# A change to a kernel

A Trainium2 kernel in raw Bass. Each change is traced through the code before it is run; then its result is given, and at the end why.

## The inputs

From the reference program:

~~~python
kernel_name = 'mk_seq_postln_d2_jaxref_r4_2c34e3'
~~~

The reference program's inputs, by name, type and shape:

~~~text
L0_attn_X: float32 [4, 1024, 256]
L0_attn_W_Q: float32 [8, 256, 32]
L0_attn_W_K: float32 [8, 256, 32]
L0_attn_W_V: float32 [8, 256, 32]
L0_attn_W_G: float32 [256, 256]
L0_attn_W_O: float32 [256, 256]
L0_attn_gn_weight: float32 [256]
L0_attn_gn_bias: float32 [256]
L0_ffn_w1_w: float32 [1024, 256]
L0_ffn_w1_s: float32 [1024]
L0_ffn_w2_w: float32 [1024, 256]
L0_ffn_w2_s: float32 [1024]
L0_ffn_h1_w: float32 [1024, 1024]
L0_ffn_h1_s: float32 [1024]
L0_ffn_h2_w: float32 [1024, 1024]
L0_ffn_h2_s: float32 [1024]
L0_ffn_w3_w: float32 [256, 1024]
L0_ffn_w3_s: float32 [256]
L1_attn_W_k: float32 [256, 256]
L1_attn_W_v: float32 [256, 256]
L1_attn_W_q: float32 [256, 256]
L1_ffn_W_r: float32 [256, 256]
L1_ffn_W_k: float32 [256, 256]
L1_ffn_W_v: float32 [256, 256]
L1_ffn_mu_r: float32 [256]
L1_ffn_mu_k: float32 [256]
~~~

## The kernel

This version passes the check below. Parts that the changes do not touch are left out, as marked.

~~~python
from contextlib import ExitStack
import concourse.bass as bass
from concourse import mybir
F32 = mybir.dt.float32
F32R = mybir.dt.float32r
I32 = mybir.dt.int32
ALU = mybir.AluOpType
ACT = mybir.ActivationFunctionType
AX_X = mybir.AxisListType.X
P = 128
BATCH, LENGTH, DIM = 4, 1024, 256
HEADS, HEAD = 8, 32
GROUPS, PER_GROUP = 2, 4
# ... lines 14 to 30 left out
class Steps:
    def __init__(self, eng, sem, per_chunk):
        self.eng, self.sem, self.per_chunk = eng, sem, per_chunk
    def begin(self, c):
        self.c, self.k = c, 0
    def done(self, ins):
        ins.then_inc(self.sem, 1)
        self.k += 1
# ... lines 39 to 42 left out
def build(nc, xT_d, x_d, rope_d, causal_d, ident_d, decay_d, wa_d, wo_d, gnw_d, gnb_d,
# ... lines 44 to 46 left out
    def sb(ctx, name, shape, dtype=F32):
        return ctx.enter_context(nc.sbuf_tensor(name, shape, dtype))
    def sem(ctx, name):
        return ctx.enter_context(nc.semaphore(name))
    with top:
        bank = [top.enter_context(nc.psum_tensor(f"bank{n}", [P, 512], F32)) for n in range(8)]
        ident = sb(top, "ident", [P, P])
        inv_pow = sb(top, "inv_pow", [P, 2 * HEADS])
# ... lines 55 to 82 left out
        def row_stats(steps, r, rows):
            for b in rows:
                ins = nc.vector.bn_stats(out=stats[:, b, :], in_=r[:, b, :])
            steps.done(ins)
        def layernorm(dve, steps, r, mv, rstd, ve_ready, rstd_ready, c, done_sem, meanwhile=None,
                      have_stats=False):
            if not have_stats:
                steps.wait()
                row_stats(steps, r, range(BATCH))
            steps.wait()
            nc.vector.tensor_tensor(mv[:, :, 0], stats[:, :, 1], stats[:, :, 4], ALU.add)
            nc.vector.tensor_tensor(spread[:], stats[:, :, 1], stats[:, :, 4], ALU.subtract)
            steps.done(nc.vector.tensor_tensor(mv[:, :, 1], stats[:, :, 2], stats[:, :, 5], ALU.add))
            steps.wait()
            nc.vector.tensor_scalar(mv[:, :, 0], mv[:, :, 0], 0.5, None, ALU.mult)
            nc.vector.tensor_tensor(spread[:], spread[:], spread[:], ALU.mult)
            steps.done(nc.vector.tensor_scalar(mv[:, :, 1], mv[:, :, 1], 1.0 / DIM, EPS, ALU.mult, ALU.add))
            steps.wait()
            nc.vector.scalar_tensor_tensor(out=mv[:, :, 1], in0=spread[:], scalar=0.25, in1=mv[:, :, 1],
                                           op0=ALU.mult, op1=ALU.add).then_inc(ve_ready, 1)
# ... lines 103 to 109 left out
        def moments(steps, r, mv, ve_ready):
            steps.wait()
            row_stats(steps, r, range(BATCH))
            steps.wait()
            nc.vector.tensor_tensor(mv[:, :, 0], stats[:, :, 1], stats[:, :, 4], ALU.add)
            nc.vector.tensor_tensor(spread[:], stats[:, :, 1], stats[:, :, 4], ALU.subtract)
            steps.done(nc.vector.tensor_tensor(mv[:, :, 1], stats[:, :, 2], stats[:, :, 5], ALU.add))
            steps.wait()
            nc.vector.tensor_scalar(mv[:, :, 0], mv[:, :, 0], -0.5, None, ALU.mult)
            nc.vector.tensor_tensor(spread[:], spread[:], spread[:], ALU.mult)
            steps.done(nc.vector.tensor_scalar(mv[:, :, 1], mv[:, :, 1], 1.0 / DIM, EPS, ALU.mult, ALU.add))
            steps.wait()
            nc.vector.scalar_tensor_tensor(out=mv[:, :, 1], in0=spread[:], scalar=0.25, in1=mv[:, :, 1],
                                           op0=ALU.mult, op1=ALU.add).then_inc(ve_ready, 1)
        def inverse_root(steps, x, y, z):
            steps.wait()
            steps.done(nc.vector.tensor_scalar(y.bitcast(I32), x.bitcast(I32), 1, None, ALU.arith_shift_right))
            steps.wait()
            steps.done(nc.vector.tensor_scalar(y.bitcast(I32), y.bitcast(I32), -1, 0x5F3759DF, ALU.mult, ALU.add))
            for _ in range(3):
                steps.wait()
                steps.done(nc.vector.tensor_tensor(z, y, y, ALU.mult))
                steps.wait()
                steps.done(nc.vector.scalar_tensor_tensor(out=z, in0=z, scalar=-0.5, in1=x,
                                                          op0=ALU.mult, op1=ALU.mult))
                steps.wait()
                steps.done(nc.vector.scalar_tensor_tensor(out=y, in0=z, scalar=1.5, in1=y,
                                                          op0=ALU.add, op1=ALU.mult))
# ... lines 138 to 141 left out
        with ExitStack() as ctx:
# ... lines 143 to 146 left out
            decay = sb(ctx, "decay", [P, GROUPS, P])
# ... lines 148 to 151 left out
            qk = sb(ctx, "qk", [P, 2, BATCH, 2 * DIM])
            turned = sb(ctx, "turned", [P, 2 * DIM])
            qkT = sb(ctx, "qkT", [P, 2, BATCH, 4, P])
            v = sb(ctx, "v", [P, 2, BATCH, DIM])
            gate = sb(ctx, "gate", [P, 2, BATCH, DIM])
            gate_b = sb(ctx, "gate_b", [P, BATCH, DIM])
            v_mean = sb(ctx, "v_mean", [P, KD, HEADS])
            probs = sb(ctx, "probs", [P, 2, PER_GROUP, 2, GROUPS, P])
# ... lines 160 to 166 stand in the diff
            r1 = (sb(ctx, "r1", [P, BATCH, DIM]), y4)
            look = sb(ctx, "look", [P, PIECE])
            mv1 = sb(ctx, "mv1", [P, BATCH, 2])
            rstd1 = sb(ctx, "rstd1", [P, BATCH])
            shift1 = sb(ctx, "shift1", [P, BATCH])
            const_in = sem(ctx, "const_in")
# ... lines 173 to 177 left out
            v_done = sem(ctx, "v_done")
            gate_done = sem(ctx, "gate_done")
            wv_mean = sem(ctx, "wv_mean")
            wv_done = sem(ctx, "wv_done")
            gw_done = sem(ctx, "gw_done")
            rope_done = sem(ctx, "rope_done")
            turn_done = sem(ctx, "turn_done")
            t_done = sem(ctx, "t_done")
# ... lines 186 to 191 stand in the diff
            var_done = sem(ctx, "var_done")
            rgn_done = sem(ctx, "rgn_done")
            sum_done = sem(ctx, "sum_done")
            state_done = sem(ctx, "state_done")
            ysq_done = sem(ctx, "ysq_done")
            z_done = sem(ctx, "z_done")
# ... lines 198 to 200 left out
            r1_done = sem(ctx, "r1_done")
# ... lines 202 to 218 left out
            def banks_of(n, b):
                return bank[2 * b:2 * b + 2] if isinstance(n, int) and n == 0 else bank[0:2]
# ... lines 221 to 231 left out
            def _(sp):
# ... lines 233 to 246 left out
                sp.dma_start(ident[:], ident_d).then_inc(const_in, 16)
# ... lines 248 to 251 left out
                sp.dma_start(gnw[:], gnw_d.broadcast_to([P, DIM])).then_inc(const_in, 16)
                sp.dma_start(gnb[:], gnb_d.broadcast_to([P, DIM])).then_inc(const_in, 16)
# ... lines 254 to 263 left out
                def body(c, parity, more_x):
# ... lines 265 to 269 left out
                    if not (isinstance(c, int) and c < 2):
                        store(c - 2, parity)
                    if not (isinstance(c, int) and c == 0):
                        sp.wait_ge(r1_done, c * 2)
# ... lines 274 to 281 left out
                for dst, col in ((w1r, COL_W1), (w2r, COL_W2), (w3r, COL_W3)):
                    n = dst.shape[1] * dst.shape[2]
                    sp.dma_start(dst[:].bitcast(F32).rearrange("p k n -> p (k n)"),
                                 ffn_s[:, col:col + n]).then_inc(w123_in, 16)
# ... lines 286 to 288 left out
                sp.dma_start(s3[:], s3_d.broadcast_to([P, DIM])).then_inc(ffn_in, 16)
# ... lines 290 to 299 left out
            def _(pe):
                def project(n, parity, b):
                    if b == 0:
                        pe.wait_ge(xT_in[parity], loaded(n, parity))
                    if not (isinstance(n, int) and n == 0):
                        pe.wait_ge(rope_done, n * BATCH + b)
                        pe.wait_ge(v_done, n * BATCH + b)
                        pe.wait_ge(gate_done, n * BATCH + b)
                    for half in range(2):
                        if isinstance(n, int) and n == 0 and b == 0:
# ... lines 310 to 318 left out
                def turn(n, parity, b):
                    pe.wait_ge(rope_done, n * BATCH + b + 1)
                    if not (isinstance(n, int) and n == 0):
                        pe.wait_ge(probs_done, n * 8)
                    elif b == 0:
                        pe.wait_ge(v_done, BATCH)
                        pe.wait_ge(gate_done, BATCH)
                        pe.wait_ge(rope_done, BATCH)
                    for t in range(4):
                        ins = nc.tensor.transpose(bank[4 + b][:, t * P:t * P + P],
                                                  qk[:, parity, b, t * P:t * P + P], ident[:])
                    ins.then_inc(t_done, 1)
                def scores(c, parity, r):
                    if r == 0:
                        pe.wait_ge(qkT_done, c * BATCH + BATCH)
                    else:
                        pe.wait_ge(probs_done, c * 8 + 4)
                    for b2 in range(2):
                        for g in range(GROUPS):
                            for j in range(PER_GROUP):
                                rows = slice(HEAD * j, HEAD * j + HEAD)
                                col = (b2 * GROUPS + g) * P
                                ins = nc.tensor.matmul(bank[4 + j][:, col:col + P],
# ... lines 342 to 376 stand in the diff
                                                      z[:, b, k * P:k * P + P], ident[:])
                        ins.then_inc(zt_ps, 1)
                def out_product(c):
                    pe.wait_ge(zT_done, c * 2 + 2)
                    for b in range(BATCH):
                        for k in range(KD):
                            ins = nc.tensor.matmul(bank[2 + b // 2][:, (b % 2) * DIM:(b % 2) * DIM + DIM],
# ... lines 384 to 386 left out
                            ins.then_inc(wo_ps, 1)
                def body(c, parity, follow, attend, more, more2):
                    n, other = c + 1, 1 - parity
                    if attend:
                        scores(c, parity, 0)
                    if more:
# ... lines 393 to 400 stand in the diff
                        turn_z(c - 1, attend)
                    if more:
                        project(n, other, 3)
                    if follow:
                        out_product(c - 1)
                    if more:
# ... lines 407 to 417 stand in the diff
                pe.wait_ge(const_in, 16 * N_CONST)
                for b in range(BATCH):
                    turn(0, 0, b)
                schedule1(pe, body)
            @block.scalar
            def _(act):
                def value_gate(n, parity, b):
                    act.wait_ge(proj_done, n * BATCH + b + 1)
                    pb = banks_of(n, b)[1]
                    nc.scalar.copy(v[:, parity, b, :], pb[:, 0:DIM]).then_inc(v_done, 1)
# ... lines 428 to 442 stand in the diff
                        ins = nc.scalar.activation(r1[parity][:, b, :], r1[parity][:, b, :], ACT.Identity,
                                                   scale=rstd1[:, b:b + 1], bias=shift1[:, b:b + 1])
                    ins.then_inc(ln1_done, 1)
                def z_out(c):
                    for k in range(KD):
                        act.wait_ge(zt_ps, c * 2 + k + 1)
                        nc.scalar.copy(zT[:, k, :], bank[2 + k][:]).then_inc(zT_done, 1)
                def turned_out(n, parity, b):
                    act.wait_ge(t_done, n * BATCH + b + 1)
                    nc.scalar.copy(qkT[:, parity, b, :, :], bank[4 + b][:].rearrange("p (t n) -> p t n", t=4)
# ... lines 453 to 455 left out
                def add_low_bits(c):
                    act.wait_ge(low_bits, c + 1)
                    nc.scalar.activation(look[:], look[:].bitcast(I32), ACT.Copy,
                                         accum_out=low_sum[:, bass.ds(c, 1)]).then_inc(low_added, 1)
                def body(c, parity, follow, attend, more, more2):
                    n, other = c + 1, 1 - parity
# ... lines 462 to 469 stand in the diff
                        value_gate(n, other, 2)
                    if follow:
                        z_out(c - 1)
                    if more:
                        value_gate(n, other, 3)
# ... lines 475 to 485 stand in the diff
                            look_load(c + 1)
                    else:
                        normalise(c - 1, other)
                for b in range(BATCH):
                    value_gate(0, 0, b)
                look_load(0)
# ... lines 492 to 496 left out
            def _(pool):
                nc.gpsimd.memset(inv_pow[:], -0.5).then_inc(pow_ready, 1)
                for b in range(BATCH):
                    nc.gpsimd.memset(state[:, b, :, :], 0.0).then_inc(state_done, 1)
                pool.wait_ge(pow_ready, 1)
                pool.wait_ge(state_done, BATCH)
                pool.wait_ge(const_in, 16 * N_CONST)
                def gate_norm(c, parity, h):
                    rows = slice(2 * h, 2 * h + 2)
                    pool.wait_ge(gate_done, c * BATCH + 2 * h + 2)
                    if not (isinstance(c, int) and c == 0):
                        pool.wait_ge(z_done, (c - 1) * 2 + h + 1)
                    nc.gpsimd.tensor_tensor(gate_b[:, rows], gate[:, parity, rows],
                                            gnb[:].unsqueeze(1).broadcast_to([P, 2, DIM]), ALU.mult).then_inc(gw_done, 1)
                    pool.wait_ge(gw_done, c * 4 + 2 * h + 1)
                    nc.gpsimd.tensor_tensor(gate[:, parity, rows], gate[:, parity, rows],
# ... lines 513 to 521 stand in the diff
                def group_root(c, h):
                    rows = slice(2 * h, 2 * h + 2)
                    pool.wait_ge(var_done, c * 2 + h + 1)
                    nc.gpsimd.tensor_tensor(rgn[:, rows].rearrange("p b h -> p (b h)"),
                                            var[:, rows].rearrange("p b h -> p (b h)"),
                                            inv_pow[:, 0:2 * HEADS], ALU.pow).then_inc(rgn_done, 1)
                def root(c):
                    pool.wait_ge(ve1, c + 1)
                    if not (isinstance(c, int) and c == 0):
# ... lines 531 to 534 left out
                def body(c, parity, follow, attend, more, more2):
                    if attend:
                        gate_norm(c, parity, 0)
                    if follow:
                        group_root(c - 1, 1)
                    if attend:
# ... lines 541 to 548 left out
                    if follow:
                        root(c - 1)
                    if attend:
# ... lines 552 to 555 left out
            def _(dve):
                norms = [Steps(dve, gn_steps[h], N_GN) for h in range(2)]
                ln1 = Steps(dve, ln1_steps, N_LN1)
                def centre_values(k):
                    w = wa[:, k, 2 * DIM:3 * DIM].rearrange("p (h e) -> p h e", e=HEAD)
                    nc.vector.tensor_reduce(v_mean[:, k, :], w, AX_X, ALU.add).then_inc(wv_mean, 1)
                    dve.wait_ge(wv_mean, k + 1)
                    nc.vector.scalar_tensor_tensor(out=w, in0=v_mean[:, k, :].unsqueeze(2).broadcast_to([P, HEADS, HEAD]),
                                                   scalar=-1.0 / HEAD, in1=w, op0=ALU.mult,
                                                   op1=ALU.add).then_inc(wv_done, 1)
                def rotate(n, parity, b):
# ... lines 567 to 569 left out
                    pb = banks_of(n, b)
                    raw = pb[0][:].rearrange("p (e two) -> p e two", two=2)
                    sin = rope[:, parity, 1, :].rearrange("p (e two) -> p e two", two=2)
                    tur = turned[:].rearrange("p (e two) -> p e two", two=2)
                    q = qk[:, parity, b, :]
                    nc.vector.tensor_tensor(q, pb[0][:], rope[:, parity, 0, :], ALU.mult)
                    if not (isinstance(n, int) and n == 0 and b == 0):
# ... lines 577 to 580 left out
                    nc.vector.tensor_tensor(q, q, turned[:], ALU.add).then_inc(rope_done, 1)
                def masked(c, r):
                    dve.wait_ge(scores_done, c * 2 + r + 1)
                    for j in range(PER_GROUP):
                        nc.vector.tensor_tensor(
                            probs[:, r, j, :, :, :].rearrange("p b g n -> p (b g) n"),
                            bank[4 + j][:].rearrange("p (x n) -> p x n", n=P),
# ... lines 588 to 594 stand in the diff
                    dve.wait_ge(var_sum, c * 2 + h + 1)
                    nc.vector.tensor_scalar(vflat, vflat, 1.0 / HEAD, EPS, ALU.mult, ALU.add).then_inc(var_done, 1)
                def gated(c, parity, h):
                    steps = norms[h]
# ... lines 599 to 618 stand in the diff
                    if not (isinstance(c, int) and c < 2):
                        dve.wait_ge(x1_out[parity], (c - parity) * 8)
                    for n in range(2):
                        dve.wait_ge(wo_ps, c * 2 + n + 1)
                        nc.vector.tensor_tensor(r1[parity][:, 2 * n:2 * n + 2, :],
                                                bank[2 + n][:].rearrange("p (b d) -> p b d", b=2),
                                                xtok[:, parity, 2 * n:2 * n + 2, :], ALU.add).then_inc(r1_done, 1)
                def norm_stats(c, parity):
                    ln1.begin(c)
                    dve.wait_ge(r1_done, c * 2 + 2)
                    if not (isinstance(c, int) and c == 0):
# ... lines 630 to 632 left out
                    nc.vector.tensor_tensor(mv1[:, :, 0], stats[:, :, 1], stats[:, :, 4], ALU.add)
                    nc.vector.tensor_tensor(spread[:], stats[:, :, 1], stats[:, :, 4], ALU.subtract)
                    ln1.done(nc.vector.tensor_tensor(mv1[:, :, 1], stats[:, :, 2], stats[:, :, 5], ALU.add))
# ... lines 636 to 638 left out
                    ln1.done(nc.vector.tensor_scalar(mv1[:, :, 1], mv1[:, :, 1], 1.0 / DIM, EPS, ALU.mult, ALU.add))
                    ln1.wait()
                    nc.vector.scalar_tensor_tensor(out=mv1[:, :, 1], in0=spread[:], scalar=0.25, in1=mv1[:, :, 1],
                                                   op0=ALU.mult, op1=ALU.add).then_inc(ve1, 1)
# ... lines 643 to 647 left out
                def body(c, parity, follow, attend, more, more2):
                    n, other = c + 1, 1 - parity
                    if attend:
                        masked(c, 0)
                    if follow:
# ... lines 653 to 655 left out
                    if follow:
                        gated(c - 1, other, 1)
                    if attend:
                        masked(c, 1)
                        spread_of(c, 0)
                    else:
                        dve.wait_ge(low_added, CHUNKS)
                        nc.vector.tensor_reduce(low_all[:], low_sum[:], AX_X, ALU.add).then_inc(low_done, 1)
# ... lines 664 to 667 left out
                    if attend:
# ... lines 669 to 671 left out
                    if follow:
                        residual(c - 1, other)
                        norm_stats(c - 1, other)
                    if attend:
# ... lines 676 to 728 left out
        with ExitStack() as ctx:
# ... lines 730 to 758 left out
            def bank_of(n):
                return bank[(n if n < KH else n + 2) % 4]
# ... lines 761 to 770 left out
            def along_j(x):
                return x.unsqueeze(2).broadcast_to([P, HALF, BS, BS])
            def along_i(x):
                return x.unsqueeze(3).broadcast_to([P, HALF, BS, BS])
# ... lines 775 to 823 left out
            def tensor_program(pe, narrow_w):
# ... lines 825 to 831 left out
                def weight(col, k, n, a, z):
                    return t["ffn"][:, col + k * n + a:col + k * n + z]
                def transposes(src, lo, ps):
                    for k in range(KD):
                        for b in range(BATCH):
                            ins = nc.tensor.transpose(bank[lo + k][:, b * P:b * P + P], src[:, b, k * P:k * P + P],
                                                      ident[:])
# ... lines 839 to 842 left out
                def product(out, pairs, first=True, last=True):
                    for n, (a, b) in enumerate(pairs):
                        ins = nc.tensor.matmul(out, a, b, start=(first and n == 0), stop=(last and n == len(pairs) - 1))
                    return ins
                def up(c, tiles, first=False):
                    if tiles[0] == 0:
# ... lines 849 to 851 left out
                    for m in tiles:
# ... lines 853 to 855 left out
                        elif m == 1 and not (isinstance(c, int) and c < 3):
                            pe.wait_ge(gated4, (c - 2) * 2)
                        elif m == 5 and not first:
                            pe.wait_ge(scaled_done, c * 2)
                        elif m == 2 and not (isinstance(c, int) and c == 0):
# ... lines 861 to 864 left out
                        cols = slice(m * P, m * P + P)
                        for n in range(2):
# ... lines 867 to 872 left out
                            ins = product(bank[pair(m) + n][:], pairs)
# ... lines 874 to 904 left out
                def down(c):
# ... lines 906 to 910 left out
                    for b in range(BATCH):
                        rows = slice(b * P, b * P + P)
                        out = bank[b // 2][:, (b % 2) * DIM:(b % 2) * DIM + DIM]
                        if narrow_w:
                            pairs = [(x[:, k, rows], w3r[:, k, :]) for k in range(KH) for x in (t["a_hi"], t["a_lo"])]
# ... lines 916 to 919 left out
                        else:
                            ins = product(out, [(t["a"][:, k, rows], weight(COL_W3, k, DIM, 0, DIM)) for k in range(KH)])
                        if b % 2:
                            ins.then_inc(w3_ps, 1)
                def scan_inputs(c, ffn):
                    pe.wait_ge(x2T_done, c * 2 + 2)
                    for b in range(BATCH):
# ... lines 927 to 929 left out
                        elif b == 3:
                            pe.wait_ge(kvq_done, c * 2 * BATCH + 4)
                        for n, (a, z) in enumerate(((0, 512), (512, 768))):
                            ins = product(bank[lo + n][:, 0:z - a],
                                          [(wide_b[:, k, b * P:b * P + P], wkvq[:, k, a:z]) for k in range(KD)])
                        ins.then_inc(kvq_ps, 1)
                def by_row(src, w, lo, ps):
                    for b in range(BATCH):
                        ins = product(bank[lo + b // 2][:, (b % 2) * DIM:(b % 2) * DIM + DIM],
# ... lines 939 to 941 left out
                def mix_in(c):
                    pe.wait_ge(mixk_done, c * 2 + 2)
                    for m in range(KD):
                        product(bank[4 + m][:], [(wk[:, k, m * P:m * P + P], wide_a[:, k, :]) for k in range(KD)]
# ... lines 946 to 948 left out
                def body(i, ffn, scan, mix, more):
                    c, d = i - 1, i - 2
                    if ffn:
                        up(i, range(2, KH - 1), first=not scan)
# ... lines 953 to 957 left out
                    if ffn:
                        up(i, [KH - 1])
# ... lines 960 to 982 left out
                    if ffn:
                        hidden(i, 1, 2)
                        if more:
                            if mix:
                                pe.wait_ge(sig_done, d * 2 + 2)
                            elif scan:
# ... lines 989 to 992 left out
                        if more:
                            up(i + 1, range(2))
                        down(i)
                x1_transposed(0)
                up(0, range(2))
                schedule(pe, body)
            def scalar_program(act, narrow_w):
# ... lines 1000 to 1004 left out
                def evacuate(dst, lo, c, ps, done):
                    for k in range(KD):
                        act.wait_ge(ps, c * 2 + k + 1)
                        nc.scalar.copy(dst[:, k, :], bank[lo + k][:]).then_inc(done, 1)
# ... lines 1009 to 1012 left out
                def product_hi(c, m):
                    act.wait_ge(prod_done, c * KH + m + 1)
                    nc.scalar.copy(t["a_hi"][:, m, :], t["whole"][:, m % 4, :]).then_inc(hi_done, 1)
# ... lines 1016 to 1027 left out
                def body(i, ffn, scan, mix, more):
                    c, d = i - 1, i - 2
                    started = isinstance(i, int) and i == 0
                    if mix and not ffn:
                        scan_tanh(d, BATCH - 1, 1)
                    if ffn:
                        for m in range(KH):
# ... lines 1035 to 1048 left out
                            nc.scalar.activation(dst, bank[pair(m)][:], ACT.Silu, scale=s1[:, m:m + 1]
# ... lines 1050 to 1058 left out
                    elif scan:
                        evacuate(wide_b, 6, c, x2T_ps, x2T_done)
                    def silu_tanh():
# ... lines 1062 to 1065 left out
                        nc.scalar.activation(tmp[:, HALF:NB, :, :].rearrange("p n i j -> p (n i j)"),
                                             t["Sq"][:].rearrange("p b d -> p (b d)"), ACT.Square
                                             ).then_inc(sq_tanh, 1)
                    def kvq_out(b):
# ... lines 1070 to 1073 left out
                        nc.scalar.copy(kvq[:, b, 0:512], bank[lo][:]).then_inc(kvq_done, 1)
                        nc.scalar.copy(kvq[:, b, 512:768], bank[lo + 1][:, 0:DIM]).then_inc(kvq_done, 1)
# ... lines 1076 to 1079 left out
                    def normalise(r, rstd, shift, ready, done):
# ... lines 1081 to 1084 left out
                        ins.then_inc(done, 1)
                    def mix_parts():
                        nc.scalar.copy(x3T[:, :, :, 0], x3T[:, :, :, P]).then_inc(x3T_col, 1)
                        act.wait_ge(x3T_col, d + 1)
                        for k in range(KD):
                            act.wait_ge(x3T_ps, d * 2 + k + 1)
                            nc.scalar.copy(x3T[:, k, :, 1:P + 1], bank[4 + k][:].rearrange("p (b n) -> p b n", b=BATCH)
                                           ).then_inc(x3T_done, 1)
                        act.wait_ge(x3T_done, d * 2 + 2)
                        if not (isinstance(i, int) and i == 2):
# ... lines 1095 to 1104 left out
                    if scan:
# ... lines 1106 to 1110 left out
                        nc.scalar.activation(tmp[:, 0:HALF, :, :].rearrange("p n i j -> p (n i j)").rearrange(
                            "p (b d) -> p b d", b=BATCH), kvq[:, :, 0:DIM], ACT.Square).then_inc(ksq_done, 1)
                    for n in range(2 * KH):
# ... lines 1114 to 1119 left out
                        if n == 2:
                            if mix:
                                mix_parts()
                            if scan:
                                nc.scalar.copy(t["x2res"][:], x2[:]).then_inc(x2_kept, 1)
# ... lines 1125 to 1131 left out
                        if n == KH - 1:
                            if mix:
                                act.wait_ge(dk_ps, d * 2 + 2)
                                for k in range(KD):
                                    nc.scalar.activation(wide_a[:, k, :], bank[4 + k][:], ACT.Relu).then_inc(relu_done, 1)
                                act.wait_ge(relu_done, d * 2 + 2)
                                for k in range(KD):
                                    nc.scalar.activation(wide_a[:, k, :], wide_a[:, k, :], ACT.Square).then_inc(kact_done, 1)
                                if isinstance(i, int) and i == 2:
# ... lines 1141 to 1143 left out
                                for r in range(2):
                                    act.wait_ge(dr_ps, d * 2 + r + 1)
                                    nc.scalar.activation(y4[:, 2 * r:2 * r + 2, :],
                                                         bank[6 + r][:].rearrange("p (b d) -> p b d", b=2),
# ... lines 1148 to 1154 left out
            def gpsimd_program(pool, narrow_w):
                t = tn if narrow_w else tw
                def root(dst, src, n, expo, ready, done, c):
                    pool.wait_ge(ready, c + 1)
                    nc.gpsimd.tensor_tensor(dst, src, expo[:, 0:n], ALU.pow).then_inc(done, 1)
                def root_and_shift(n, ready, rooted, done, c):
# ... lines 1161 to 1164 left out
                    nc.gpsimd.tensor_tensor(shift[:], rstd[:], mv[:, :, 0], ALU.mult).then_inc(done, 1)
                def help_step(c, s):
                    for hf in range(2):
                        q, st = half_blocks(t, s, hf)[2:4]
# ... lines 1169 to 1173 left out
                        nc.gpsimd.tensor_tensor(sq, st, along_j(q), ALU.mult).then_inc(readq_done, 1)
# ... lines 1175 to 1181 left out
                def body(i, ffn, scan, mix, more):
# ... lines 1183 to 1194 left out
                    last = isinstance(i, int) and i == CHUNKS
# ... lines 1196 to 1206 left out
            def vector_program(dve, narrow_w):
# ... lines 1208 to 1211 left out
                nc.vector.tensor_scalar(nu_r[:], mu_r[:], -1.0, 1.0, ALU.mult, ALU.add).then_inc(prep, 1)
                nc.vector.tensor_scalar(nu_k[:], mu_k[:], -1.0, 1.0, ALU.mult, ALU.add).then_inc(prep, 1)
                for k in range(KD):
                    for col in (0, P):
                        nc.vector.memset(x3T[:, k, :, col], 0.0).then_inc(prep, 1)
# ... lines 1217 to 1250 left out
                def parts(s, hf):
                    k, v, q, st, _ = half_blocks(t, s, hf)
# ... lines 1253 to 1257 left out
                def read_out(c, s, hf, steps):
                    k, v, q, st, w = parts(s, hf)
                    dve.wait_ge(post_tanh, c * 8 + 2 * s + hf + 1)
                    steps.done(nc.vector.tensor_tensor(w, st, along_j(q), ALU.mult))
                    steps.wait()
                    nc.vector.tensor_reduce(Sq[:, s, hf * HALF * BS:(hf + 1) * HALF * BS].rearrange(
                        "p (n i) -> p n i", i=BS), w, AX_X, ALU.add).then_inc(sq_done, 1)
                def update(c, s, hf):
                    k, v, q, st, w = parts(s, hf)
# ... lines 1267 to 1276 left out
                    nc.vector.tensor_tensor(st, st, w, ALU.add).then_inc(pre_tanh, 1)
# ... lines 1278 to 1281 left out
                def last_step(c, s):
                    for hf in range(2):
                        k, v, q, st, dl = half_blocks(t, s + 1, hf)
# ... lines 1285 to 1291 left out
                    for hf in range(2):
# ... lines 1293 to 1295 left out
                        nc.vector.tensor_tensor(st, st, outer, ALU.add).then_inc(pre_tanh, 1)
                        nc.vector.tensor_reduce(Sq[:, s, hf * HALF * BS:(hf + 1) * HALF * BS].rearrange(
                            "p (n i) -> p n i", i=BS), sq, AX_X, ALU.add).then_inc(sq_done, 1)
# ... lines 1299 to 1317 left out
                def mix_inputs(d, n, dst, mu, done):
                    for k in range(KD):
                        dve.wait_ge(part_done, d * 4 + 2 * n + k + 1)
                        w = dst[:, k, :].rearrange("p (b n) -> p b n", b=BATCH)
                        nc.vector.scalar_tensor_tensor(out=w, in0=x3T[:, k, :, 1:P + 1], scalar=mu[:, k:k + 1],
                                                       in1=w, op0=ALU.mult, op1=ALU.add).then_inc(done, 1)
                def mix_result(d):
                    ln4.begin(d)
                    for n in range(2):
# ... lines 1327 to 1329 left out
                        nc.vector.scalar_tensor_tensor(out=w, in0=w, scalar=1.0,
                                                       in1=bank[4 + n][:].rearrange("p (b d) -> p b d", b=2),
                                                       op0=ALU.add, op1=ALU.mult).then_inc(gated4, 1)
# ... lines 1333 to 1338 left out
                def ffn_out(c, meanwhile=None):
                    ln2.begin(c)
                    dve.wait_ge(x1res_in, (c + 1) * 16)
                    for n in range(2):
# ... lines 1343 to 1348 left out
                        nc.vector.tensor_tensor(w, w, t["x1res"][:, 2 * n:2 * n + 2, :], ALU.add).then_inc(r2_done, 1)
# ... lines 1350 to 1452 left out
def kernel(**inputs):
# ... lines 1454 to 1457 left out
    def tiles(w):
# ... lines 1459 to 1495 left out
~~~

## The check

Each version is built for the chip and then run in the instruction-level simulator with its race detector on. The run must end, and the outputs must be finite and agree with the reference within bounds. A version can fail by a data race, a semaphore race, a deadlock, NaN or inf, wrong values, a read of memory that it has not written, or a refusal by the build. The simulator fills memory that was never written with NaN and refuses most reads of bytes that still belong to an earlier tile.

## Change 1, to the kernel above

~~~diff
--- before.py
+++ after.py
@@ -160,7 +160,9 @@
             state = sb(ctx, "state", [P, BATCH, GROUPS, P])
             var = sb(ctx, "var", [P, BATCH, HEADS])
             rgn = sb(ctx, "rgn", [P, BATCH, HEADS])
-            y_up = sb(ctx, "y_up", [P, BATCH, 2 * DIM])
+            y = sb(ctx, "y", [P, BATCH, DIM])
+            up = sb(ctx, "up", [P, BATCH, DIM])
+            yT = sb(ctx, "yT", [P, 2 * GROUPS, P])
             z = sb(ctx, "z", [P, BATCH, DIM])
             ysq = sb(ctx, "ysq", [P, BATCH, DIM])
             zT = sb(ctx, "zT", [P, KD, TOK])
@@ -186,6 +188,10 @@
             qkT_done = sem(ctx, "qkT_done")
             scores_done = sem(ctx, "scores_done")
             probs_done = sem(ctx, "probs_done")
+            up_ps = sem(ctx, "up_ps")
+            up_out = sem(ctx, "up_out")
+            yT_ps = sem(ctx, "yT_ps")
+            yT_out = sem(ctx, "yT_out")
             y_done = sem(ctx, "y_done")
             y_out = sem(ctx, "y_out")
             var_sum = sem(ctx, "var_sum")
@@ -342,35 +348,47 @@
                                                        qkT[rows, parity, 2 * r + b2, 2 + g, :],
                                                        qkT[rows, parity, 2 * r + b2, g, :], start=True, stop=True)
                     ins.then_inc(scores_done, 1)
-                def outputs(c, parity, b, follow):
-                    pe.wait_ge(v_done, c * BATCH + b + 1)
-                    pe.wait_ge(state_done, c * BATCH + b + 1)
-                    if b < 2:
+                def outputs(c, parity, r, follow):
+                    pe.wait_ge(v_done, c * BATCH + 2 * r + 2)
+                    if r == 0:
                         if follow:
-                            pe.wait_ge(y_out, (c - 1) * BATCH + b + 3)
+                            pe.wait_ge(up_out, c * 2)
                     elif follow:
-                        pe.wait_ge(r1_done, (c - 1) * 2 + b - 1)
+                        pe.wait_ge(r1_done, (c - 1) * 2 + 2)
                     else:
-                        pe.wait_ge(y_out, c * BATCH + b - 1)
-                    pb = bank[2 + b % 2]
-                    for g in range(GROUPS):
-                        nc.tensor.matmul(pb[:, DIM + g * P:DIM + g * P + P],
-                                               qk[:, parity, b, DIM + g * P:DIM + g * P + P],
+                        pe.wait_ge(up_out, c * 2 + 1)
+                    tiles = [(2 * r + b2, g, (b2 * GROUPS + g) * P) for b2 in range(2) for g in range(GROUPS)]
+                    pe.wait_ge(state_done, c * BATCH + 2 * r + 2)
+                    if r == 0:
+                        if follow:
+                            pe.wait_ge(y_out, c * 2)
+                    elif not follow:
+                        pe.wait_ge(y_out, c * 2 + 1)
+                    for n, (b, g, col) in enumerate(tiles):
+                        nc.tensor.matmul(bank[2][:, col:col + P], state[:, b, g, :], qkT[:, parity, b, g, :],
+                                         start=(n == 0), stop=False, skip_group_check=True)
+                    for b, g, col in tiles:
+                        ins = nc.tensor.matmul(bank[3][:, col:col + P], qk[:, parity, b, DIM + g * P:DIM + g * P + P],
                                                v[:, parity, b, g * P:g * P + P], start=True, stop=True)
-                    for g in range(GROUPS):
-                        nc.tensor.matmul(pb[:, g * P:g * P + P], qkT[:, parity, b, g, :], state[:, b, g, :],
-                                         start=True, stop=False, skip_group_check=True)
+                    ins.then_inc(up_ps, 1)
+                    pe.wait_ge(probs_done, c * 8 + 4 * r + 4)
+                    for b, g, col in tiles:
                         for j in range(PER_GROUP):
                             h = g * PER_GROUP + j
-                            if g == 0 and b % 2 == 0:
-                                pe.wait_ge(probs_done, c * 8 + 4 * (b // 2) + j + 1)
-                            ins = nc.tensor.matmul(pb[:, h * HEAD:h * HEAD + HEAD], probs[:, b // 2, j, b % 2, g, :],
-                                             v[:, parity, b, h * HEAD:h * HEAD + HEAD], start=False,
-                                             stop=(j == PER_GROUP - 1), skip_group_check=True)
+                            ins = nc.tensor.matmul(bank[2][HEAD * j:HEAD * j + HEAD, col:col + P],
+                                                   v[:, parity, b, h * HEAD:h * HEAD + HEAD],
+                                                   probs[:, r, j, b - 2 * r, g, :], start=False, stop=True,
+                                                   skip_group_check=True)
+                    ins.then_inc(yT_ps, 1)
+                def turn_back(c, r):
+                    pe.wait_ge(yT_out, c * 2 + r + 1)
+                    for x in range(2 * GROUPS):
+                        ins = nc.tensor.transpose(bank[2][:, x * P:x * P + P], yT[:, x, :], ident[:])
                     ins.then_inc(y_done, 1)
                 def turn_z(c, attend):
                     pe.wait_ge(z_done, c * 2 + 2)
-                    pe.wait_ge(y_out, (c + 1) * BATCH + (2 if attend else 0))
+                    pe.wait_ge(y_out, (c + 1) * 2 + (1 if attend else 0))
+                    pe.wait_ge(up_out, (c + 1) * 2 + (1 if attend else 0))
                     for k in range(KD):
                         for b in range(BATCH):
                             ins = nc.tensor.transpose(bank[2 + k][:, b * P:b * P + P],
@@ -393,8 +411,8 @@
                         project(n, other, 1)
                     if attend:
                         outputs(c, parity, 0, follow)
-                        outputs(c, parity, 1, follow)
                         scores(c, parity, 1)
+                        turn_back(c, 0)
                     if more:
                         project(n, other, 2)
                     if follow:
@@ -407,11 +425,11 @@
                         for b in range(BATCH):
                             turn(n, other, b)
                     if attend:
-                        outputs(c, parity, 2, follow)
+                        outputs(c, parity, 1, follow)
                     if more2:
                         project(c + 2, parity, 0)
                     if attend:
-                        outputs(c, parity, 3, follow)
+                        turn_back(c, 1)
                 for b in range(BATCH):
                     project(0, 0, b)
                 project(1, 1, 0)
@@ -428,15 +446,26 @@
                     if b % 2 == 0 and not (isinstance(n, int) and n < 2):
                         act.wait_ge(z_done, (n - 2) * 2 + b // 2 + 1)
                     nc.scalar.activation(gate[:, parity, b, :], pb[:, DIM:2 * DIM], ACT.Silu).then_inc(gate_done, 1)
-                def y_copy(c, b):
-                    act.wait_ge(y_done, c * BATCH + b + 1)
+                def first_copies(c, r):
+                    rows = slice(2 * r, 2 * r + 2)
+                    act.wait_ge(up_ps, c * 2 + r + 1)
                     if not (isinstance(c, int) and c == 0):
-                        act.wait_ge(sum_done, (c - 1) * BATCH + b + 1)
-                        if b % 2 == 0:
-                            act.wait_ge(z_done, (c - 1) * 2 + b // 2 + 1)
-                            act.wait_ge(var_sum, (c - 1) * 2 + b // 2 + 1)
-                    nc.scalar.activation(ysq[:, b, :], bank[2 + b % 2][:, 0:DIM], ACT.Square).then_inc(ysq_done, 1)
-                    nc.scalar.copy(y_up[:, b, :], bank[2 + b % 2][:]).then_inc(y_out, 1)
+                        act.wait_ge(sum_done, (c - 1) * BATCH + 2 * r + 2)
+                    nc.scalar.copy(up[:, rows], bank[3][:].rearrange("p (b d) -> p b d", b=2)).then_inc(up_out, 1)
+                    act.wait_ge(yT_ps, c * 2 + r + 1)
+                    if not (isinstance(c, int) and c == 0 and r == 0):
+                        act.wait_ge(y_done, c * 2 + r)
+                    nc.scalar.copy(yT[:], bank[2][:].rearrange("p (x n) -> p x n", n=P)).then_inc(yT_out, 1)
+                def y_copy(c, r):
+                    rows = slice(2 * r, 2 * r + 2)
+                    turned_y = bank[2][:].rearrange("p (b d) -> p b d", b=2)
+                    act.wait_ge(y_done, c * 2 + r + 1)
+                    if not (isinstance(c, int) and c == 0):
+                        act.wait_ge(var_sum, (c - 1) * 2 + r + 1)
+                    nc.scalar.activation(ysq[:, rows], turned_y, ACT.Square).then_inc(ysq_done, 1)
+                    if not (isinstance(c, int) and c == 0):
+                        act.wait_ge(z_done, (c - 1) * 2 + r + 1)
+                    nc.scalar.copy(y[:, rows], turned_y).then_inc(y_out, 1)
                 def normalise(c, parity):
                     act.wait_ge(rs1, c + 1)
                     for b in range(BATCH):
@@ -462,8 +491,8 @@
                     if more:
                         value_gate(n, other, 1)
                     if attend:
+                        first_copies(c, 0)
                         y_copy(c, 0)
-                        y_copy(c, 1)
                     if follow and not (isinstance(c, int) and c == 1):
                         normalise(c - 2, parity)
                     if more:
@@ -475,11 +504,11 @@
                         for b in range(BATCH):
                             turned_out(n, other, b)
                     if attend:
-                        y_copy(c, 2)
+                        first_copies(c, 1)
                     if more2:
                         value_gate(c + 2, parity, 0)
                     if attend:
-                        y_copy(c, 3)
+                        y_copy(c, 1)
                         add_low_bits(c)
                         if more:
                             act.wait_ge(low_added, c + 1)
@@ -513,9 +542,9 @@
                                             gnw[:].unsqueeze(1).broadcast_to([P, 2, DIM]),
                                             ALU.mult).then_inc(gw_done, 1)
                 def move_state(c, b):
-                    pool.wait_ge(y_out, c * BATCH + b + 1)
+                    pool.wait_ge(up_out, c * 2 + b // 2 + 1)
                     st = state[:, b, :, :].rearrange("p g e -> p (g e)")
-                    nc.gpsimd.tensor_tensor(st, st, y_up[:, b, DIM:2 * DIM], ALU.add).then_inc(sum_done, 1)
+                    nc.gpsimd.tensor_tensor(st, st, up[:, b], ALU.add).then_inc(sum_done, 1)
                     pool.wait_ge(sum_done, c * BATCH + b + 1)
                     nc.gpsimd.tensor_tensor(st, st, decay[:].rearrange("p g e -> p (g e)"),
                                             ALU.mult).then_inc(state_done, 1)
@@ -588,7 +617,7 @@
                             causal[:].unsqueeze(1).broadcast_to([P, 4, P]), ALU.mult).then_inc(probs_done, 1)
                 def spread_of(c, h):
                     rows = slice(2 * h, 2 * h + 2)
-                    dve.wait_ge(ysq_done, c * BATCH + 2 * h + 2)
+                    dve.wait_ge(ysq_done, c * 2 + h + 1)
                     vflat = var[:, rows].rearrange("p b h -> p (b h)")
                     nc.vector.tensor_reduce(vflat, ysq[:, rows].rearrange("p b (h e) -> p (b h) e", e=HEAD),
                                             AX_X, ALU.add).then_inc(var_sum, 1)
@@ -599,20 +628,19 @@
                     steps.begin(c)
                     rows = slice(2 * h, 2 * h + 2)
                     dve.wait_ge(rgn_done, c * 2 + h + 1)
-                    dve.wait_ge(y_out, c * BATCH + 2 * h + 2)
-                    yh = y_up[:, rows, 0:DIM].rearrange("p b (h e) -> p b h e", e=HEAD)
-                    for b in range(2):
-                        ins = nc.vector.tensor_tensor(
-                            yh[:, b], yh[:, b], rgn[:, 2 * h + b, :].unsqueeze(2).broadcast_to([P, HEADS, HEAD]), ALU.mult)
-                    steps.done(ins)
+                    dve.wait_ge(y_out, c * 2 + h + 1)
+                    yh = y[:, rows].rearrange("p b (h e) -> p (b h) e", e=HEAD)
+                    steps.done(nc.vector.tensor_tensor(
+                        yh, yh, rgn[:, rows].rearrange("p b h -> p (b h)").unsqueeze(2).broadcast_to(
+                            [P, 2 * HEADS, HEAD]), ALU.mult))
                     steps.wait()
                     dve.wait_ge(gw_done, c * 4 + 2 * h + 2)
-                    steps.done(nc.vector.tensor_tensor(y_up[:, rows, 0:DIM], y_up[:, rows, 0:DIM],
+                    steps.done(nc.vector.tensor_tensor(y[:, rows], y[:, rows],
                                                        gate[:, parity, rows], ALU.mult))
                     if not (isinstance(c, int) and c == 0):
                         dve.wait_ge(zt_ps, c * 2)
                     steps.wait()
-                    nc.vector.tensor_tensor(z[:, rows], y_up[:, rows, 0:DIM], gate_b[:, rows], ALU.add).then_inc(z_done, 1)
+                    nc.vector.tensor_tensor(z[:, rows], y[:, rows], gate_b[:, rows], ALU.add).then_inc(z_done, 1)
                     steps.end()
                 def residual(c, parity):
                     dve.wait_ge(xtok_in[parity], loaded(c, parity))
~~~

### Trace

1. The hunks in order.
 - Buffers: `y_up` [P,4,512] goes; `y`, `up` [P,4,256] and `yT` [P,4,128] come. 8192 B become 10240 B per partition.
 - Semaphores: `up_ps`, `up_out`, `yT_ps`, `yT_out` are added.
 - `outputs` works per pair r: transposed y in bank 2, state update in bank 3. `turn_back` is new; `turn_z` counts change.
 - PE body: `outputs(c,0)`, `scores(c,1)`, `turn_back(c,0)`; later `outputs(c,1)`, `project(c+2)`, `turn_back(c,1)`.
 - ACT: `first_copies` and a pairwise `y_copy`, both placed in the body.
 - Pool: `move_state` reads `up` after `up_out`.
 - DVE: `spread_of` and `gated` use pair counts and `y`.

2. Algebra. Before, y[n,e] was qkT.T @ state plus probs.T @ v. Now lhsT=`state[:, b, g, :]` and rhs=`qkT[:, parity, b, g, :]` give [e,n]. lhsT=`v[...h*HEAD...]` (K=128, M=32) and rhs=`probs[:, r, j, b - 2 * r, g, :]` give the 32 rows of head j, placed at partitions 32j. The same products appear, transposed. `turn_back` sends block x = b2*2+g back to [n,e] at column x*128, and `"p (b d) -> p b d", b=2` gives d = g*128+e. The layout agrees.

3. Do the accumulate flags in bank 2 lose data? Only n=0 has `start=True`. The Trainium skill's PSUM page says this clears the bits of the whole 2 KiB bank over the written quadrants. M=128 covers all four. Tiles 1 to 3 then find clear bits and overwrite, setting bits on their columns. The M=32 products with `start=False` find bits set and add. No further start flag reaches bank 2 before `yT_ps`; the `start=True` products in between go to `bank[3]`, each complete in one matmul. Sums are right.

4. Is a 32-partition output legal? Starts are 0, 32, 64, 96 and M=32. The TensorE page of the Trainium skill allows column tiles there. All have K=128, hence one row tile; the page on PSUM warns only of different row tiles in one bank. Legal. Both operands are F32 SBUF tensors.

5. Bank 2 and 3 reuse, c=0. `project(0,0,1)` used banks 2 and 3. `turn(0,0,0)` waited `v_done`, `gate_done`, `rope_done` at 4, so every reader is finished. `outputs(0,0)` needs no more. `turn_back(0,0)` waits `yT_out` 1, after the copy out of bank 2. `outputs(0,1)` waits `up_out` 1 and `y_out` 1. `turn_back(0,1)` waits `yT_out` 2. All counts start from zero and step by one per pair.

6. Middle trip c=3. `outputs(3,0)`: `up_out` 6 means `first_copies(2,1)` emptied bank 3; `y_out` 6 means `y_copy(2,1)` emptied bank 2. `turn_z(2, True)` writes both banks after `y_out` 7 and `up_out` 7, the pair-0 copies of chunk 3. `z_out(2)` empties them before `out_product(2)` through `zT_done` 6. `outputs(3,1)` waits `r1_done` (3-1)*2+2 = 6, both halves of `residual(2)`. Is its missing `y_out` wait on the follow path a hole? No: `turn_z` in the same PE stream already waited for it. For the tail, `turn_z(last, False)` waits (last+1)*2 on both, exactly the total.

7. ACT reads bank 2 twice in `y_copy`, with `y_out` on the second only. ACT is strict FIFO by the Trainium skill's PSUM page, and the second instruction's completion follows the first. Meanwhile PE works on banks 4 to 7 or 0 and 1, so no bank collision arises.

8. SBUF write-after-read, c=3, r=1.
 - `up`: `sum_done` (2)*4+4 = 12, the sums of `move_state(2,3)`. Closed.
 - `yT`: `y_done` 3*2+1 = 7, `turn_back(3,0)` has read it. For r=0, 6 is `turn_back(2,1)`. Closed.
 - `ysq`: `var_sum` 2*2+2 = 6, `spread_of(2,1)`. Closed.
 - `y`: `z_done` 6, the last read in `gated(2,1)`. Closed.
 - `state`: PE reads it before the matmul carrying `up_ps`; MATMULs complete in program order; ACT's `up_out` follows, and `move_state` waits `up_out`. Closed.
 - `qk`, `v`, `probs`: `project(c+2)` and `scores(c+1,0)` come after `outputs(c,1)` in PE order, so overwriters gated on their results are late enough. `turn_back(c,1)` reads only `yT` and `ident`.

9. Read-after-write. `state_done` starts at 4 from the memsets; `outputs(c,r)` needs 4c+2r+2, that is batches up to 2r+1 after chunk c-1. `v_done` has the same form. `probs_done` 8c+4r+4 is the full `masked(c,r)`. `qkT` is covered by `scores(c,0)` waiting `qkT_done` c*4+4. `gated` waits `y_out` c*2+h+1 and `spread_of` waits `ysq_done` c*2+h+1, each one increment per pair. In `move_state`, b//2 gives 0,0,1,1, the right pair.

10. Can the new waits close a cycle? Take c=3. PE `outputs(3,0)` needs `masked(3,0)`, first in the DVE body. ACT `first_copies(3,0)` follows; then `scores(3,1)` needs only `probs_done` 28. `turn_back(3,0)` needs `yT_out` 7, which ACT gives without waiting on `y_copy`. `y_copy(3,0)` follows, and `spread_of(3,0)` on DVE. `turn_z(2)` needs `gated(2,1)`, before `masked(3,1)` on DVE. `outputs(3,1)` needs `residual(2)`, which needs `out_product(2)`, earlier on PE. ACT: `first_copies(3,1)` precedes `value_gate(5,0)`, which needs `project(5,0)` issued before `turn_back(3,1)`; then `y_copy(3,1)`. The orders agree on both engines.

11. Is Pool a threat? `move_state(c,2)` now waits the whole pair, so it needs `r1_done` +2 instead of +1. `residual` issues both halves in succession and `out_product` increments `wo_ps` for both beforehand, so nothing on Pool stands between them. The exact Pool slots of `move_state` are left out.

12. Shapes. `"p b (h e) -> p (b h) e"` on `y[:, rows]`: b steps 256 = 8*32, so it merges into 16 groups. `rgn` merges to 16 and broadcasts over 32. `up[:, b]` is [P,256] against `st` [P,256]; Pool touches no PSUM. `gated` still has two `steps.done`, so N_GN stands.

13. Space grows by 2 KiB and semaphores by four; totals cannot be formed from the printed lines. No printed line still names `y_up`.

14. Weighing. No race, cycle or wrong flag was found. The riskiest new access is the in-place reuse of bank 2 by `turn_back`, closed by `pe.wait_ge(yT_out, c * 2 + r + 1)`. Beside it stands the `start=False` column-tile accumulation, closed by the bank-wide clear of the first matmul. The remaining risk is the unseen space total. The forecast is a pass.

Verdict before the run: it passes the check (chance of passing: 86 in 100).

### Result

The version passed the check. It also gave the right result on a Trainium2 chip.

## Why change 1 passed

A near version failed with a data race:

~~~text
RaceCondition: Single-core race (core 0)
WRITE(state) without proper synchronization with prior op READ(state) which is PE instruction #61, but this WRITE is only synchronized with PE instructions through #60.
Prior Instruction I-276 :  PE Matmult wait:S[state_done]>=2 out=[dt.float32@bank2_set:[[512, 128], [1, 128]]] in=[dt.float32@qkT_set:[[4096, 128], [1, 128]], dt.float32@state_set:[[1024, 128], [1, 128]]] start_tensor_calc=True stop_tensor_calc=False tile_size=(128, 128) tile_position=(0, 0) 
[cut]
~~~

From that version to this one:

~~~diff
--- before.py
+++ after.py
@@ -359,8 +359,4 @@
                         pe.wait_ge(up_out, c * 2 + 1)
                     tiles = [(2 * r + b2, g, (b2 * GROUPS + g) * P) for b2 in range(2) for g in range(GROUPS)]
-                    for b, g, col in tiles:
-                        ins = nc.tensor.matmul(bank[3][:, col:col + P], qk[:, parity, b, DIM + g * P:DIM + g * P + P],
-                                               v[:, parity, b, g * P:g * P + P], start=True, stop=True)
-                    ins.then_inc(up_ps, 1)
                     pe.wait_ge(state_done, c * BATCH + 2 * r + 2)
                     if r == 0:
@@ -372,4 +368,8 @@
                         nc.tensor.matmul(bank[2][:, col:col + P], state[:, b, g, :], qkT[:, parity, b, g, :],
                                          start=(n == 0), stop=False, skip_group_check=True)
+                    for b, g, col in tiles:
+                        ins = nc.tensor.matmul(bank[3][:, col:col + P], qk[:, parity, b, DIM + g * P:DIM + g * P + P],
+                                               v[:, parity, b, g * P:g * P + P], start=True, stop=True)
+                    ins.then_inc(up_ps, 1)
                     pe.wait_ge(probs_done, c * 8 + 4 * r + 4)
                     for b, g, col in tiles:
~~~

The place that could break most easily is `state`, which PE reads and Pool overwrites. In `outputs`, matmuls into `bank[2]` take `state[:, b, g, :]` as an operand. `move_state` waits only `pool.wait_ge(up_out, c * 2 + b // 2 + 1)` before it adds `up` into `state`. No semaphore is attached to the state reads themselves.

What keeps it right is the position of `ins.then_inc(up_ps, 1)`: on the last `bank[3]` matmul, after the four reads. By the Trainium skill's TensorE page, MATMULs complete in program order, so `up_ps`, then ACT's copy and `up_out`, then Pool's write all follow the reads.

The near version issued the `bank[3]` group and its `up_ps` first, and the state reads afterwards. Its message names I-276, a matmul into `bank2` that reads `state_set`, waits `state_done>=2` and has `start_tensor_calc=True`: the `n == 0` matmul of `outputs(0, 0)`. That is PE instruction #61, while the write was ordered only through #60, likely the matmul that carried `up_ps`. The printed part of the message does not name the writer; the add in `move_state` is likely. The rule comes from the message and the skill page together: a signal covers its own matmul and earlier ones, never a later read. The near version on a chip: not run.

The trace in hindsight. The forecast was right. The bullet on `state` in step 8 decided it: "PE reads it before the matmul carrying `up_ps`". That is exactly the order the near version reversed. Step 14 ranked the reuse of bank 2 by `turn_back` as riskiest and did not name this order.

Recounted: 8192 B to 10240 B, `sum_done` 12, `y_done` 7, `r1_done` 6 and `probs_done` 28 all agree with the code.

The result settles the space and semaphore totals left open in step 13. It also settles the Pool slots of `move_state` that step 11 could not see, so far as deadlock is concerned.

To carry over. When matmuls are regrouped and one semaphore on a later matmul also releases a buffer that earlier ones read, check that every read of that buffer is issued before the matmul that carries the increment.
